# A change to a kernel

A Trainium2 kernel in Tile. Each change is traced through the code before it is run; then its result is given, and at the end why.

## The inputs

From the reference program:

~~~python
kernel_name = 'mk_seq_postln_d1_jaxref_r8_c759ae'
_drawn_inputs = setup_inputs
def setup_inputs(seed: int=0):
    np.random.seed(seed)
    _w = jnp.asarray
    def _L0_attn_setup():
        import jax, jax.numpy as jnp
        import numpy as np
        D_MODEL = 128
        N_HEADS = 16
        WINDOW = 32
        SEQ = 512
        BATCH = 1
        NEG_INF = -1e+30
        key = jax.random.key(seed)
        ks = jax.random.split(key, 5)
        scale = 0.02
        inp = {'x': jax.random.normal(ks[0], (BATCH, SEQ, D_MODEL), jnp.float32)}
        for i, name in enumerate(['Wq', 'Wk', 'Wv', 'Wo']):
            inp[name] = jax.random.normal(ks[1 + i], (D_MODEL, D_MODEL), jnp.float32) * scale
        for name in ['bq', 'bk', 'bv', 'bo']:
            inp[name] = jnp.zeros((D_MODEL,), jnp.float32)
        return inp
    _L0_attn_in = _L0_attn_setup()
    def _L0_ffn_setup():
        import jax, jax.numpy as jnp
        import numpy as np
        B, S, D, E, F, TOP_K = (4, 256, 128, 8, 512, 2)
        key = jax.random.key(seed)
        k0, k1, k2, k3 = jax.random.split(key, 4)
        init = lambda k, shape, fan: (jax.random.normal(k, shape, jnp.float32) / np.sqrt(fan)).astype(jnp.float32)
        return {'x': jax.random.normal(k0, (B, S, D), jnp.float32), 'gate_w': init(k1, (D, E), D), 'w1': init(k2, (E, D, F), D), 'b1': jnp.zeros((E, F), jnp.float32), 'w2': init(k3, (E, F, D), F), 'b2': jnp.zeros((E, D), jnp.float32)}
    _L0_ffn_in = _L0_ffn_setup()
    _d = {'L0_attn_x': _L0_attn_in['x'], 'L0_attn_Wq': _L0_attn_in['Wq'], 'L0_attn_bq': _L0_attn_in['bq'], 'L0_attn_Wk': _L0_attn_in['Wk'], 'L0_attn_bk': _L0_attn_in['bk'], 'L0_attn_Wv': _L0_attn_in['Wv'], 'L0_attn_bv': _L0_attn_in['bv'], 'L0_attn_Wo': _L0_attn_in['Wo'], 'L0_attn_bo': _L0_attn_in['bo'], 'L0_ffn_gate_w': _L0_ffn_in['gate_w'], 'L0_ffn_w1': _L0_ffn_in['w1'], 'L0_ffn_b1': _L0_ffn_in['b1'], 'L0_ffn_w2': _L0_ffn_in['w2'], 'L0_ffn_b2': _L0_ffn_in['b2']}
    _x0 = _d['L0_attn_x']
    _d['L0_attn_x'] = jax.random.normal(jax.random.fold_in(jax.random.key(seed), 1), (32, 256, 128), dtype=_x0.dtype)
    del _x0
    return _d
def setup_inputs(seed=0):
    import zlib
    import numpy as np
    out = dict(_drawn_inputs(seed))
    spreads = {'L0_attn_bq': (0.0, 0.8),
     'L0_attn_bk': (0.0, 0.8),
     'L0_attn_bv': (0.0, 0.1),
     'L0_attn_bo': (0.0, 0.1),
     'L0_ffn_b1': (0.0, 0.1),
     'L0_ffn_b2': (0.0, 0.1)}
    factors = {'L0_attn_Wq': 7.801, 'L0_attn_Wk': 7.443}
    for name, (base, spread) in spreads.items():
        noise = np.random.default_rng([zlib.crc32(name.encode()), seed]).standard_normal(out[name].shape)
        drawn = base * np.exp(spread * noise) if base else spread * noise
        out[name] = jnp.asarray(drawn.astype(out[name].dtype))
    for name, factor in factors.items():
        out[name] = (out[name] * factor).astype(out[name].dtype)
    return out
~~~

## The kernel

This version passes the check below. Parts that the changes do not touch are left out, as marked.

~~~python
# ... lines 1 to 3 stand in the diff
import concourse.tile as tile
from concourse import mybir
from concourse.bass import ts
from concourse.masks import make_identity
from concourse._compat import with_exitstack
F32 = mybir.dt.float32
# ... lines 10 to 15 stand in the diff
AX = mybir.AxisListType
PSUM = bass.MemoryType.PSUM
P = 128
TB = 512
NT = TB // P
W = 32
NEG = -1.0e30
# ... lines 23 to 83 stand in the diff
    tc: tile.TileContext,
    x: bass.AP,
    Wq: bass.AP,
    bq: bass.AP,
    Wk: bass.AP,
    bk: bass.AP,
    Wv: bass.AP,
    bv: bass.AP,
    Wo: bass.AP,
    bo: bass.AP,
# ... lines 94 to 99 left out
):
    nc = tc.nc
    B, S, D = x.shape
    E, _, F = w1.shape
    H = 16
    HD = D // H
    HG = P // W
    NG = H // HG
    NB = S // W
    NBLK = B * S // TB
    FC = F // P
    DE = D + E
    WC = F + FC * D + FC + D
    SCALE = 1.0 / math.sqrt(HD)
    xf = x.rearrange("b s d -> (b s) d").rearrange("(n j p) d -> n p j d", j=NT, p=P)
    of = out.rearrange("b s d -> (b s) d").rearrange("(n j p) d -> n p j d", j=NT, p=P)
    const = ctx.enter_context(tc.tile_pool(name="const", bufs=1))
    io = ctx.enter_context(tc.tile_pool(name="io", bufs=3))
    p1 = ctx.enter_context(tc.tile_pool(name="p1", bufs=1))
    p2 = ctx.enter_context(tc.tile_pool(name="p2", bufs=2))
    p3 = ctx.enter_context(tc.tile_pool(name="p3", bufs=3))
    small = ctx.enter_context(tc.tile_pool(name="small", bufs=3))
    keep = ctx.enter_context(tc.tile_pool(name="keep", bufs=1))
    wpool = ctx.enter_context(tc.tile_pool(name="wpool", bufs=6))
    dram = ctx.enter_context(tc.tile_pool(name="dram", bufs=1, space=bass.MemoryType.DRAM))
# ... lines 125 to 128 left out
    segs = []
    for n in SEGMENTS:
        R = n * TB // P + 2
        nt = E * R + E
# ... lines 133 to 138 left out
    seg_of = [g for g in segs for _ in range(g["n"])]
    assert len(seg_of) == NBLK
    xt = {}
    def load_x(i):
        xt[i] = io.tile([P, NT, D], F32, tag="x", name=f"x_{i}")
        nc.sync.dma_start(xt[i], xf[i])
    load_x(0)
    NR = E * FC + 4
    rows = const.tile([NR, P], F32, name="rows")
    nc.scalar.dma_start(rows[0 : E * FC, :], b1.rearrange("e (c f) -> (e c) f", f=P))
    for n, src in enumerate((bq, bk, bv, bo)):
# ... lines 150 to 156 left out
    for t, src in ((wq_sb, Wq), (wk_sb, Wk), (wv_sb, Wv), (wog[:, 0:D], Wo), (gate_sb, gate_w)):
        nc.sync.dma_start(t, src)
    wcat = dram.tile([E, P, WC], F32, name="wcat")
# ... lines 160 to 179 left out
    qmask = const.tile([P, HG], F32, name="qmask")
# ... lines 181 to 191 left out
    bq_c, bk_c, bv_c, bo_c = (biases[:, E * FC + n : E * FC + n + 1] for n in range(4))
    bqm = const.tile([P, HG], F32, name="bqm")
# ... lines 194 to 278 left out
    for g in segs:
# ... lines 280 to 282 left out
        base = const.tile([P, E + 1], F32, name=f"base_{g['first']}")
# ... lines 284 to 286 left out
        done = const.tile([1, E + 1], F32, name=f"done_{g['first']}")
        nc.gpsimd.iota(done, pattern=[[g["R"] // 2, E + 1]], base=0, channel_multiplier=0,
                       allow_small_or_imprecise_dtypes=True)
        g["done"] = done
    bank = ps_y.tile([P, 2 * 2 * P], F32, name="bank")
    xT_bank = bank[:, 0 : 2 * P]
    y_bank = bank[:, 2 * P :].rearrange("p (n d) -> p n d", d=D)
    issued = {}
    def apart(engine, dma, others, reason):
        if issued.get(engine) in others:
            engine.nop()
        ins = issued[engine] = dma()
        for o in others:
            tc.declare_no_dep(ins.ins, o.ins, reason=reason)
        return ins
# ... lines 302 to 318 stand in the diff
        nc.tensor.matmul(t[:, 0, :], wq_sb, d["xT"], start=True, stop=True)
        nc.tensor.matmul(t[:, 1, :], wk_sb, d["xT"], start=True, stop=True)
        for j in range(NT):
            nc.tensor.matmul(
                t[:, 2 + j // 2, (j % 2) * DE : (j % 2 + 1) * DE], d["xT"][:, ts(j, P)], wvg,
# ... lines 324 to 346 stand in the diff
    def v_in(i, h):
        nc.sync.dma_start(
            v_bds[i % 2][h * W : (h + 1) * W, :, h * W : (h + 1) * W],
            st[i]["vd"][:, h * W : (h + 1) * W].rearrange("(n k) c -> k n c", k=W),
        )
    def x_bias(i):
        vx = st[i]["vx"]
        xb = p2.tile([P, NT, DE], F32, tag="xb", name=f"xb_{i}")
        nc.gpsimd.tensor_tensor(xb[:, :, 0:D], xt[i], bcast(brow[:, 0:D], 1, NT), ALU.add)
        nc.gpsimd.tensor_tensor(
            xb[:, :, D:DE], vx[:, :, D:DE], bcast(brow[:, D:DE], 1, NT), ALU.add
        )
        st[i]["xb"] = xb
    def scores(i, u):
# ... lines 361 to 368 left out
        for n in range(NB):
            t0 = u * S + n * W
            for g in range(NG):
                rows_g = slice(g * W, (g + 1) * W)
                if n == 0:
                    keys = bcast(d["kT"][rows_g, t0 : t0 + W], 1, 2)
                else:
                    keys = d["kT"][rows_g, t0 - W : t0 + W]
# ... lines 377 to 382 left out
    def greatest(i, u, half):
        d = st[i]
        d["mx", u, half] = small.tile([P, 2 * NB], F32, tag="mx", name=f"mx_{i}_{u}_{half}")
        src = d["s_ps", u][:, 2 * half : 2 * half + 2].rearrange("p g n k -> p (g n) k")
        nc.vector.tensor_reduce(d["mx", u, half], src, AX.X, ALU.max)
    def less_max(i, u, half):
        d = st[i]
        gs = slice(2 * half, 2 * half + 2)
        nc.vector.tensor_tensor(
            d["s", u][:, gs].rearrange("p g n k -> p (g n) k"),
            d["s_ps", u][:, gs].rearrange("p g n k -> p (g n) k"),
            bcast(d["mx", u, half], 2, 2 * W), ALU.subtract,
        )
    def exps(i, u, half):
        s = st[i]["s", u][:, 2 * half : 2 * half + 2].rearrange("p g n k -> p (g n k)")
        nc.scalar.activation(s, s, AF.Exp, scale=SCALE)
    def transposed(i, u, half):
        gs = slice(2 * half, 2 * half + 2)
        if half == 0:
            st[i]["pT", u] = p1.tile([P, NG, NB * 2 * W], F32, tag="pT", name=f"pT_{i}_{u}")
        nc.vector.transpose(
            st[i]["pT", u][:, gs].rearrange("p g k -> p (g k)"),
            st[i]["s", u][:, gs].rearrange("p g n k -> p (g n k)"),
        )
    def weighted(i, u):
        d = st[i]
        a = ps([P, 2, S], f"a_ps_{i}_{u}")
        pT = d["pT", u]
# ... lines 411 to 416 left out
                )
        for n in range(NB):
            v = v_bds[i % 2][:, u * NB + n, :].rearrange("p (c g) -> p g c", g=NG)
            for g in range(NG):
                cols = min(2 * W, S - n * W)
                nc.tensor.matmul(
                    a[g * W : (g + 1) * W, 0, n * W : n * W + cols], v[:, g],
                    pT[:, g, (2 * n + 1) * W : (2 * n + 1) * W + cols],
                    start=False, stop=(n == NB - 1), skip_group_check=True,
                )
# ... lines 427 to 433 stand in the diff
    def scaled(i, u):
        aT = p1.tile([P, S], F32, tag="aT", name=f"aT_{i}_{u}")
        nc.vector.tensor_tensor(aT, st[i]["a", u][:, 0, :], st[i]["r", u], ALU.mult)
        st[i]["aT", u] = aT
    def output(i, u):
        d = st[i]
        t = ps([P, 2, DE], f"o_ps_{i}_{u}")
        for j in range(2):
            nc.tensor.matmul(t[:, j, :], d["aT", u][:, ts(j, P)], wog, start=True, stop=True)
        d["o", u] = t
    def residual(i, u):
# ... lines 445 to 451 stand in the diff
        for j in range(n):
            nc.vector.bn_stats(bn[:, j, :], src[:, j, 0:D])
            nc.vector.bn_aggr(mv[:, j, :], bn[:, j, :])
        return mv
    def root(mv, n, name):
        rstd = small.tile([P, n], F32, tag="rstd", name=f"rstd_{name}")
        nc.gpsimd.tensor_scalar(rstd, mv[:, :, 1], EPS, None, ALU.add)
        nc.gpsimd.tensor_tensor(rstd, rstd, minus_half[:, 0:n], ALU.pow)
        return rstd
    def rooted(i, u):
        st[i]["rstd", u] = root(st[i]["mv", u], 2, f"a{i}_{u}")
    def normed(i, u):
        d = st[i]
        if u == 0:
            d["x1"] = keep.tile([P, NT, D], F32, name=f"x1_{i}")
            d["lg"] = small.tile([P, NT, E], F32, tag="lg", name=f"lg_{i}")
        js = slice(2 * u, 2 * u + 2)
        xr, mv, rstd = d["xr", u], d["mv", u], d["rstd", u]
# ... lines 470 to 480 stand in the diff
        d = st[i]
        full = [P, NT, E]
        lg = d["lg"]
        kk = tiny(i, [P, 2, NT, E], "kk")
        def first_of_greatest(vals, n):
            m = tiny(i, [P, NT], f"m{n}")
            nc.vector.tensor_reduce(m, vals, AX.X, ALU.max)
            k = kk[:, n - 1]
            nc.vector.tensor_tensor(k, vals, bcast(m, 2, E), ALU.is_equal)
# ... lines 490 to 502 left out
        d.update(kk=kk, mb=mb, gap=gap)
    def ranks(i):
        mb = st[i]["mb"]
        r_ps = ps([P, NT + 1, E], f"r_ps_{i}")
        nc.tensor.matmul(
            r_ps[:, 0:NT, :], cnt_w[:, 0, :], mb, start=True, stop=False, skip_group_check=True
        )
        for j in range(NT):
            nc.tensor.matmul(
                r_ps[:, j + 1 : NT + 1, :], cnt_w[:, 1, :], bcast(mb[:, j, :], 1, NT - j),
                start=False, stop=(j == NT - 1), skip_group_check=True,
            )
        st[i]["r_ps"] = r_ps
    def place(i):
# ... lines 517 to 525 left out
        rows = keep.tile([P, 2, NT], I32, name=f"rows_{i}")
# ... lines 527 to 529 left out
    def scatter(i, j, n):
        d, g = st[i], seg_of[i]
        ins = apart(
            nc.gpsimd,
            lambda: nc.gpsimd.indirect_dma_start(
                g["xs"], bass.IndirectOffsetOnAxis(ap=d["rows"][:, n, j : j + 1], axis=0),
                d["x1"][:, j, :], None,
            ),
            g["scatters"] + g["reads"], "rows of their own",
        )
        g["scatters"] = g["scatters"] + [ins]
        d["scattered"] = g["scatters"]
    def share(i):
# ... lines 543 to 552 stand in the diff
        d, g = st[i], seg_of[i]
        rows = P if last else 2 * P
        m = d["m"][last]
        row = [1, E + 1]
        q = tiny(i, row, "q")
        shift = (rows - 1) / (2 * rows)
        nc.vector.tensor_scalar(
            q, g["base"][0:1], 1.0 / rows, shift if last else -shift, ALU.mult, ALU.add
        )
# ... lines 562 to 565 left out
            nc.vector.scalar_tensor_tensor(a, g["done"], -2.0, q, ALU.mult, ALU.add)
        else:
            nc.vector.tensor_tensor(a, q, g["done"], ALU.subtract)
# ... lines 569 to 580 left out
        sel = tiny(i, [1, 2, RMAX], f"sel{int(last)}", I32)
# ... lines 582 to 590 left out
        if last:
            tail = tiny(i, [1, E], "tail", I32)
            nc.vector.tensor_copy(tail, g["base"][0:1, 0:E])
            for e in range(E):
                r = nc.values_load(
                    tail[0:1, e : e + 1], engines=[SP], min_val=0, max_val=(g["nt"] - 1) * P,
                    skip_runtime_bounds_check_because="counts of a segment's tokens bound it",
                )
                ins = apart(
                    nc.sync, lambda: nc.sync.dma_start(g["xs"][bass.ds(r, P), :], zero_t),
                    g["scatters"] + g["reads"], "rows after all tokens of the expert",
                )
                g["scatters"] = g["scatters"] + [ins]
            d["scattered"] = g["scatters"]
        else:
            dn = tiny(i, row, "dn")
            nc.vector.tensor_tensor(dn, a, c, ALU.subtract)
            nc.vector.tensor_scalar(dn, dn, float(m), 0.0, ALU.add, ALU.max)
            nc.vector.tensor_tensor(dn, dn, a, ALU.min)
# ... lines 610 to 651 stand in the diff
        for c in range(2):
            f = ts(2 * half + c, P)
            if p["k"] == 2:
                nc.tensor.matmul(h_ps[:, c, :], p["ws"][0][:, f], p["xT"], start=True, stop=True)
                continue
            for n in range(p["nt"]):
                nc.tensor.matmul(
                    h_ps[:, c, ts(n, P)], p["ws"][n][:, f], p["xT"][:, ts(n, P)],
                    start=True, stop=True,
                )
    def gelu(p, half):
        if half == 0:
            p["h"] = p2.tile([P, FC, 2 * P], F32, tag="h", name=f"h_{p['name']}")
        for c in range(2):
            b = F + FC * D + 2 * half + c
            if p["k"] == 2:
                parts = [(slice(0, 2 * P), p["ws"][0])]
            else:
                parts = [(slice(n * P, (n + 1) * P), p["ws"][n]) for n in range(p["nt"])]
            for cols, w in parts:
                nc.scalar.activation(
                    p["h"][:, 2 * half + c, cols], p["h_ps"][half][:, c, cols], AF.Gelu,
                    bias=w[:, b : b + 1],
                )
    def down(p):
        y_ps = y_bank
        for n in range(p["nt"]):
            for c in range(FC):
                nc.tensor.matmul(
                    y_ps[:, n, :], p["h"][:, c, ts(n, P)],
                    p["ws"][n][:, F + c * D : F + (c + 1) * D],
                    start=(c == 0), stop=(c == FC - 1),
                )
        p["y_ps"] = y_ps
# ... lines 686 to 698 left out
    def stored(p, n):
        g, k = seg_of[p["i"]], p["k"]
        dst = g["ys"].rearrange("(t k p) d -> t p k d", k=k, p=P)[bass.ds(p["ids"][n], 1)]
        ins = apart(
# ... lines 703 to 708 left out
        )
        g["writes"].append(ins)
    def gather(i, j, n):
        d, g = st[i], seg_of[i]
        if (j, n) == (0, 0):
            d["yg"] = p2.tile([P, NT, 2, D], F32, tag="yg", name=f"yg_{i}")
        ins = nc.gpsimd.indirect_dma_start(
            d["yg"][:, j, n, :].bitcast(I32), None, g["ys"],
            bass.IndirectOffsetOnAxis(ap=d["rows"][:, n, j : j + 1], axis=0),
# ... lines 718 to 772 stand in the diff
        n = i - g["first"] + 1
        m = certain(n) - certain(n - 1)
# ... lines 775 to 879 stand in the diff
    "L0_ffn_w2", "L0_ffn_b2",
]
def kernel(**inputs):
    import numpy as _np
    import concourse.bacc as _bacc
    import concourse.tile as _tile
    from concourse import mybir as _mybir
    from concourse.bass_utils import run_bass_kernel_spmd as _run
    nc = _bacc.Bacc("TRN2", target_bir_lowering=False, num_devices=1)
    arrays, args = {}, []
    for name in _INS:
# ... lines 891 to 893 left out
        args.append(nc.dram_tensor(f"in_{name}_dram", a.shape, dt, kind="ExternalInput").ap())
    shape = tuple(inputs["L0_attn_x"].shape)
    args.append(nc.dram_tensor("out_0_dram", shape, _mybir.dt.float32, kind="ExternalOutput").ap())
# ... lines 897 to 900 left out
~~~

## The check

Each version is built for the chip and then run in the instruction-level simulator with its race detector on. The run must end, and the outputs must be finite and agree with the reference within bounds. A version can fail by a data race, a semaphore race, a deadlock, NaN or inf, wrong values, a read of memory that it has not written, or a refusal by the build. The simulator fills memory that was never written with NaN and refuses most reads of bytes that still belong to an earlier tile. Tile gives a tile its slot at its first write; tiles of one tag take their slots in the order in which the code first writes them, while other ready work may be reordered; a deadlock over slots is found when the kernel is built.

## Change 1, to the kernel above

~~~diff
--- before.py
+++ after.py
@@ -1,3 +1,4 @@
+import heapq
 import math
 from contextlib import ExitStack
 import concourse.bass as bass
@@ -10,6 +11,10 @@
 BF16 = mybir.dt.bfloat16
 I32 = mybir.dt.int32
 SP = mybir.EngineType.SP
+PE = mybir.EngineType.PE
+ACT = mybir.EngineType.Activation
+DVE = mybir.EngineType.DVE
+POOL = mybir.EngineType.Pool
 AFTER = mybir.DependencyInfo(mybir.DependencyClass.Sync, mybir.DependencyReason.DATA)
 AF = mybir.ActivationFunctionType
 ALU = mybir.AluOpType
@@ -23,61 +28,86 @@
 EPS = 1e-5
 RMAX = 21
 SEGMENTS = (8, 5, 3)
-UNIT = 18.27
-WHEN = dict(
-    load_x=-73.35,
-    x_transposed=-24.07,
-    project=-8.8,
-    projected=-7.0,
-    v_out=-4.32,
-    v_in=9.25,
-    x_bias=7.59,
-    scores=-3.61,
-    greatest=(2.5, 2.58),
-    less_max=(3.7, 4.56),
-    exps=(5.77, 6.72),
-    transposed=(7.8, 11.23),
-)
-THEN = dict(
-    weighted=2.24,
-    inverse=4.49,
-    scaled=6.3,
-    output=7.0,
-    residual=8.59,
-    rooted=11.6,
-    normed=13.38,
-    choose=13.5,
-    ranks=13.85,
-    place=15.29,
-    share=15.33,
-)
-SELECT = (-0.75, 8.68)
-SCATTER = (3.79, -2.93, 3.57, 20.66, 24.44, 15.22, 18.18, 15.6)
-GATHER = (2.67, 6.1, 8.85, 3.96, 11.68, 14.76, 14.3, 14.31)
-SLOTS = (5.5, 9.5, 13.42)
-PAIR = dict(
-    fetch=-12.77,
-    rows_transposed=-0.96,
-    up=(0.0, 0.6),
-    gelu=(1.82, 3.71),
-    down=4.4,
-    finish=5.82,
-    stored=(8.2, 7.2),
-)
-READY = 6.0
-AFTER_END = 4.54
-COMBINE = dict(
-    weigh=3.64,
-    summed=3.87,
-    conclude=10.49,
-    put_out=11.38,
-)
+RMAX = 21
+UNIT = 17.0
+DUE = dict(pair=0.0, down=0.0, fetch=-5.0, gather=20.0, scatter=0.0, project=-8.0, final=20.0, select=0.0, choose=0.0, then=0.0)
+SWITCH = 2.0
+ROUND_DUE = 36.0
 ROUND = 1.5 * 2.0**23
 def bcast(ap, axis, n):
     ap = ap.unsqueeze(axis)
     shape = list(ap.shape)
     shape[axis] = n
     return ap.to_broadcast(shape)
+class Plan:
+    LATENCY = {PE: 0.3, ACT: 0.15, DVE: 0.06, POOL: 0.15, SP: 0.05}
+    def __init__(self, **units):
+        self.free = dict(units)
+        self.stages, self.by_key = [], {}
+    def add(self, key, costs, run, needs=(), due=0.0, takes=(), gives=(), table=None, wait=0.0):
+        g = dict(
+            key=key, costs=costs, run=run, needs=list(needs), due=due, takes=takes, gives=gives,
+            table=table, wait=wait, n=len(self.stages), then=[],
+        )
+        self.stages.append(g)
+        self.by_key[key] = g
+    def order(self):
+        for g in self.stages:
+            g["missing"] = len(g["needs"])
+            for k in g["needs"]:
+                self.by_key[k]["then"].append(g)
+        engines = {e: None for g in self.stages for e in g["costs"]}
+        idle, ready = dict.fromkeys(engines, True), {e: [] for e in engines}
+        coming, out, table, count = [], [], None, 0
+        def later(t, what, x):
+            nonlocal count
+            count += 1
+            heapq.heappush(coming, (t, count, what, x))
+        for g in self.stages:
+            if not g["needs"]:
+                later(0.0, "ready", g)
+        while coming:
+            now = coming[0][0]
+            while coming and coming[0][0] <= now:
+                _, _, what, x = heapq.heappop(coming)
+                if what == "idle":
+                    idle[x] = True
+                elif what == "ready":
+                    for e in x["costs"]:
+                        ready[e].append(x)
+                else:
+                    for b in x["gives"]:
+                        self.free[b] += 1
+                    for g in x["then"]:
+                        g["missing"] -= 1
+                        if not g["missing"]:
+                            later(now, "ready", g)
+            for e in engines:
+                if not idle[e]:
+                    continue
+                best = None
+                for g in ready[e]:
+                    if all(self.free[b] >= g["takes"].count(b) for b in g["takes"]):
+                        at = g["due"] + SWITCH * (e is ACT and g["table"] not in (None, table))
+                        if best is None or (at, g["n"]) < best[0]:
+                            best = (at, g["n"]), g
+                if best is None:
+                    continue
+                g = best[1]
+                for o in g["costs"]:
+                    ready[o].remove(g)
+                for b in g["takes"]:
+                    self.free[b] -= 1
+                cost = g["costs"][e]
+                if e is ACT and g["table"] not in (None, table):
+                    cost, table = cost + 1.28, g["table"]
+                out.append((now, g, e))
+                idle[e] = False
+                later(now + cost, "idle", e)
+                later(now + cost + self.LATENCY[e] + g["wait"], "end", g)
+        stuck = {g["key"]: g["takes"] for r in ready.values() for g in r}
+        assert len(out) == len(self.stages), (stuck, self.free)
+        return out
 @with_exitstack
 def attention_moe_kernel(
     ctx: ExitStack,
@@ -302,17 +332,17 @@
     def after(ins, others, reason):
         for o in others:
             tc.add_manual_dep(ins.ins, o.ins.name, AFTER, reason=reason)
-    events = []
-    def at(t, f, *args):
-        events.append((t, len(events), f, args))
+    def copy(engine, out, in_):
+        nc.scalar.copy(out, in_) if engine is ACT else nc.vector.tensor_copy(out, in_)
     st = [dict() for _ in range(NBLK)]
     def x_transposed(i):
         t = ps([P, TB], f"x_ps_{i}")
         for j in range(NT):
             nc.tensor.transpose(t[:, ts(j, P)], xt[i][:, j, :], idn)
-        xT = p1.tile([P, TB], F32, tag="xT", name=f"xT_{i}")
-        nc.scalar.copy(xT, t)
-        st[i]["xT"] = xT
+        st[i]["x_ps"] = t
+    def x_copied(i, engine):
+        st[i]["xT"] = p1.tile([P, TB], F32, tag="xT", name=f"xT_{i}")
+        copy(engine, st[i]["xT"], st[i]["x_ps"])
     def project(i):
         d = st[i]
         t = ps_s.tile([P, NG, TB], F32, tag="s", name=f"qkv_ps_{i}")
@@ -324,23 +354,30 @@
                 start=True, stop=True,
             )
         d["qkv"] = t
-    def projected(i):
-        d = st[i]
-        t = d["qkv"]
-        q_bd = p1.tile([P, TB // W, HG, W], F32, tag="q_bd", name=f"q_bd_{i}")
-        for h in range(HG):
-            nc.scalar.activation(
-                q_bd[:, :, h, :], t[:, 0, :].rearrange("p (n q) -> p n q", q=W), AF.Identity,
-                bias=bqm[:, h : h + 1], scale=qmask[:, h : h + 1],
-            )
-        kT = p1.tile([P, TB], F32, tag="kT", name=f"kT_{i}")
-        nc.vector.tensor_scalar(kT, t[:, 1, :], bk_c, None, ALU.add)
-        vx = p1.tile([P, NT, DE], F32, tag="vx", name=f"vx_{i}")
-        nc.scalar.copy(
-            vx.rearrange("p (a b) c -> p a b c", b=2),
-            t[:, 2:4, 0 : 2 * DE].rearrange("p a (b c) -> p a b c", c=DE),
-        )
-        d.update(q_bd=q_bd, kT=kT, vx=vx)
+    def q_spread(i, h, engine):
+        d = st[i]
+        if "q_bd" not in d:
+            d["q_bd"] = p1.tile([P, TB // W, HG, W], F32, tag="q_bd", name=f"q_bd_{i}")
+        out = d["q_bd"][:, :, h, :]
+        in_ = d["qkv"][:, 0, :].rearrange("p (n q) -> p n q", q=W)
+        bias, scale = bqm[:, h : h + 1], qmask[:, h : h + 1]
+        if engine is ACT:
+            nc.scalar.activation(out, in_, AF.Identity, bias=bias, scale=scale)
+        else:
+            nc.vector.tensor_scalar(out, in_, scale, bias, ALU.mult, ALU.add)
+    def k_biased(i, engine):
+        kT = st[i]["kT"] = p1.tile([P, TB], F32, tag="kT", name=f"kT_{i}")
+        in_ = st[i]["qkv"][:, 1, :]
+        if engine is ACT:
+            nc.scalar.activation(kT, in_, AF.Identity, bias=bk_c)
+        else:
+            nc.vector.tensor_scalar(kT, in_, bk_c, None, ALU.add)
+    def v_copied(i, engine):
+        vx = st[i]["vx"] = p1.tile([P, NT, DE], F32, tag="vx", name=f"vx_{i}")
+        copy(
+            engine, vx.rearrange("p (a b) c -> p a b c", b=2),
+            st[i]["qkv"][:, 2:4, 0 : 2 * DE].rearrange("p a (b c) -> p a b c", c=DE),
+        )
     def v_out(i):
         vd = st[i]["vd"] = dram.tile([TB, D], F32, name=f"vd_{i}")
         nc.sync.dma_start(vd.rearrange("(j p) c -> p j c", p=P), st[i]["vx"][:, :, 0:D])
@@ -427,7 +464,6 @@
         d["a", u] = a
     def inverse(i, u):
         r = p2.tile([P, S], F32, tag="r", name=f"r_{i}_{u}")
-        nc.scalar.preload_act_table_set("natural_log_exp_and_others")
         nc.scalar.activation(r, st[i]["a", u][:, 1, :], AF.Ln)
         nc.scalar.activation(r, r, AF.Exp, scale=-1.0)
         st[i]["r", u] = r
@@ -445,7 +481,9 @@
         d = st[i]
         xr = p2.tile([P, 2, DE], F32, tag="xr", name=f"xr_{i}_{u}")
         nc.vector.tensor_tensor(xr, d["o", u], d["xb"][:, 2 * u : 2 * u + 2], ALU.add)
-        d["xr", u], d["mv", u] = xr, moments(xr, 2, f"a{i}_{u}")
+        d["xr", u] = xr
+    def measured(i, u):
+        st[i]["mv", u] = moments(st[i]["xr", u], 2, f"a{i}_{u}")
     def moments(src, n, name):
         bn = small.tile([P, n, 6], F32, tag="bn", name=f"bn_{name}")
         mv = small.tile([P, n, 2], F32, tag="mv", name=f"mv_{name}")
@@ -470,11 +508,20 @@
         nmr = small.tile([P, 2], F32, tag="nmr", name=f"nmr_{i}_{u}")
         nc.vector.scalar_tensor_tensor(nmr, mv[:, :, 0], -1.0, rstd, ALU.mult, ALU.mult)
         nc.vector.tensor_tensor(d["lg"][:, js, :], xr[:, :, D:DE], bcast(rstd, 2, E), ALU.mult)
+        d["nmr", u] = nmr
+    def applied(i, u, engine):
+        d = st[i]
+        xr, mv, rstd, nmr = (d[k, u] for k in ("xr", "mv", "rstd", "nmr"))
         for j in range(2):
-            nc.scalar.activation(
-                d["x1"][:, 2 * u + j, :], xr[:, j, 0:D], AF.Identity,
-                bias=nmr[:, j : j + 1], scale=rstd[:, j : j + 1],
-            )
+            out, in_ = d["x1"][:, 2 * u + j, :], xr[:, j, 0:D]
+            if engine is ACT:
+                nc.scalar.activation(
+                    out, in_, AF.Identity, bias=nmr[:, j : j + 1], scale=rstd[:, j : j + 1]
+                )
+            else:
+                nc.vector.tensor_scalar(
+                    out, in_, mv[:, j, 0:1], rstd[:, j : j + 1], ALU.subtract, ALU.mult
+                )
     def tiny(i, shape, tag, dtype=F32):
         return small.tile(shape, dtype, tag=tag, name=f"{tag}_{i}")
     def choose(i):
@@ -543,10 +590,13 @@
         d = st[i]
         th = tiny(i, [P, NT], "th")
         nc.scalar.activation(th, d["gap"], AF.Tanh, scale=0.5)
+        d["th"] = th
+    def shared(i):
+        th = st[i]["th"]
         c = keep.tile([P, NT, 2], F32, name=f"c_{i}")
         nc.vector.tensor_scalar(c[:, :, 0], th, 0.5, 0.5, ALU.mult, ALU.add)
         nc.vector.tensor_scalar(c[:, :, 1], th, -0.5, 0.5, ALU.mult, ALU.add)
-        d["c"] = c
+        st[i]["c"] = c
     def certain(n):
         return max(0, (n * 2 * TB - E * (2 * P - 1) + 2 * P - 1) // (2 * P))
     def select(i, last):
@@ -610,42 +660,41 @@
             nd = const.tile(row, F32, name=f"done_{i}_next")
             nc.vector.tensor_tensor(nd, dn, g["done"], ALU.add)
             g["done"] = nd
-    def fetch(p):
+    def fetch(p, n):
         i, g, sel = p["i"], seg_of[p["i"]], st[p["i"]]["sel"][p["k"] == 1]
-        d = st[i]
-        p["ws"], p["ids"] = [], []
-        xg = p3.tile([P, 2, D], F32, tag="xg", name=f"xg_{p['name']}")
-        p["xg"] = xg
-        k = p["k"]
-        for n, r in enumerate(p["rs"]):
-            e = nc.values_load(
-                sel[0:1, 0, r : r + 1], engines=[SP], min_val=0, max_val=E - 1,
-                skip_runtime_bounds_check_because="at most seven comparisons are summed",
-            )
-            w = wpool.tile([P, WC], F32, tag="w", name=f"w_{p['name']}_{n}")
-            nc.sync.dma_start(w, wcat[bass.ds(e, 1)].rearrange("o p f -> (o p) f"))
-            p["ws"] += [w] * k
-            t = nc.values_load(
-                sel[0:1, 1, r : r + 1], engines=[SP], min_val=0, max_val=g["nt"] // k - 1,
-                skip_runtime_bounds_check_because="counts of a segment's tokens bound it",
-            )
-            p["ids"].append(t)
-            src = g["xs"].rearrange("(t k p) d -> t p k d", k=k, p=P)[bass.ds(t, 1)]
-            ins = apart(
-                nc.sync,
-                lambda: nc.sync.dma_start(
-                    xg[:, n * k : (n + 1) * k, :], src.rearrange("o p k d -> (o p) k d")
-                ),
-                [o for o in g["scatters"] if o not in d["scattered"]], "later tokens",
-            )
-            after(ins, d["scattered"], "rows of the tile")
-            g["reads"].append(ins)
+        r, k = p["rs"][n], p["k"]
+        if n == 0:
+            p["xg"] = p3.tile([P, 2, D], F32, tag="xg", name=f"xg_{p['name']}")
+        e = nc.values_load(
+            sel[0:1, 0, r : r + 1], engines=[SP], min_val=0, max_val=E - 1,
+            skip_runtime_bounds_check_because="at most seven comparisons are summed",
+        )
+        w = wpool.tile([P, WC], F32, tag="w", name=f"w_{p['name']}_{n}")
+        nc.sync.dma_start(w, wcat[bass.ds(e, 1)].rearrange("o p f -> (o p) f"))
+        p["ws"] += [w] * k
+        t = nc.values_load(
+            sel[0:1, 1, r : r + 1], engines=[SP], min_val=0, max_val=g["nt"] // k - 1,
+            skip_runtime_bounds_check_because="counts of a segment's tokens bound it",
+        )
+        p["ids"].append(t)
+        src = g["xs"].rearrange("(t k p) d -> t p k d", k=k, p=P)[bass.ds(t, 1)]
+        known = st[i]["scattered"]
+        ins = apart(
+            nc.sync,
+            lambda: nc.sync.dma_start(
+                p["xg"][:, n * k : (n + 1) * k, :], src.rearrange("o p k d -> (o p) k d")
+            ),
+            [o for o in g["scatters"] if o not in known], "later tokens",
+        )
+        after(ins, known, "rows of the tile")
+        g["reads"].append(ins)
     def rows_transposed(p):
         t = xT_bank
         for n in range(p["nt"]):
             nc.tensor.transpose(t[:, ts(n, P)], p["xg"][:, n, :], idn)
+    def rows_copied(p, engine):
         p["xT"] = p3.tile([P, 2 * P], F32, tag="xTm", name=f"xTm_{p['name']}")
-        nc.scalar.copy(p["xT"][:, 0 : p["nt"] * P], t[:, 0 : p["nt"] * P])
+        copy(engine, p["xT"][:, 0 : p["nt"] * P], xT_bank[:, 0 : p["nt"] * P])
     def up(p, half):
         h_ps = ps_h.tile([P, 2, 2 * P], F32, tag="h", name=f"h_ps_{p['name']}_{half}")
         p["h_ps"][half] = h_ps
@@ -718,55 +767,123 @@
         )
         issued[nc.gpsimd] = ins
         after(ins, g["writes"], "rows of all tiles")
-    def weigh(i):
+    def weigh(i, engine):
         d = st[i]
         flat = d["yg"].rearrange("p j n d -> p (j n) d")
-        nc.gpsimd.tensor_tensor(
-            flat, flat, bcast(d["c"].rearrange("p j n -> p (j n)"), 2, D), ALU.mult
-        )
-    def summed(i):
-        d = st[i]
-        acc = p2.tile([P, NT, D], F32, tag="acc", name=f"acc_{i}")
-        nc.vector.tensor_tensor(acc, d["yg"][:, :, 0, :], d["yg"][:, :, 1, :], ALU.add)
-        nc.vector.tensor_tensor(acc, acc, d["x1"], ALU.add)
-        d["acc"], d["mvf"] = acc, moments(acc, NT, f"f{i}")
-    def conclude(i):
-        d = st[i]
-        acc, mv = d["acc"], d["mvf"]
-        rstd = root(mv, NT, f"f{i}")
-        o = io.tile([P, NT, D], F32, tag="o", name=f"o_{i}", bufs=2)
-        for j in range(NT):
-            nc.gpsimd.tensor_scalar(
-                o[:, j, :], acc[:, j, :], mv[:, j, 0:1], rstd[:, j : j + 1],
-                ALU.subtract, ALU.mult,
+        eng = nc.gpsimd if engine is POOL else nc.vector
+        eng.tensor_tensor(flat, flat, bcast(d["c"].rearrange("p j n -> p (j n)"), 2, D), ALU.mult)
+    def summed(i, engine):
+        d = st[i]
+        acc = d["acc"] = p2.tile([P, NT, D], F32, tag="acc", name=f"acc_{i}")
+        eng = nc.gpsimd if engine is POOL else nc.vector
+        eng.tensor_tensor(acc, d["yg"][:, :, 0, :], d["yg"][:, :, 1, :], ALU.add)
+    def last_moments(i):
+        d = st[i]
+        nc.vector.tensor_tensor(d["acc"], d["acc"], d["x1"], ALU.add)
+        d["mvf"] = moments(d["acc"], NT, f"f{i}")
+    def last_root(i):
+        st[i]["rstdf"] = root(st[i]["mvf"], NT, f"f{i}")
+    def last_bias(i):
+        d = st[i]
+        nmr = d["nmrf"] = small.tile([P, NT], F32, tag="nmrf", name=f"nmrf_{i}")
+        nc.vector.scalar_tensor_tensor(
+            nmr, d["mvf"][:, :, 0], -1.0, d["rstdf"], ALU.mult, ALU.mult
+        )
+    def conclude(i, j, engine):
+        d = st[i]
+        if "out" not in d:
+            d["out"] = io.tile([P, NT, D], F32, tag="o", name=f"o_{i}", bufs=2)
+        out, in_ = d["out"][:, j, :], d["acc"][:, j, :]
+        scale = d["rstdf"][:, j : j + 1]
+        if engine is ACT:
+            nc.scalar.activation(
+                out, in_, AF.Identity, bias=d["nmrf"][:, j : j + 1], scale=scale
             )
-        d["out"] = o
+        else:
+            eng = nc.gpsimd if engine is POOL else nc.vector
+            eng.tensor_scalar(out, in_, d["mvf"][:, j, 0:1], scale, ALU.subtract, ALU.mult)
     def put_out(i):
         nc.sync.dma_start(of[i], st[i]["out"])
+    plan = Plan(
+        s=1, m=1, h=2, xT_bank=1, y_bank=1,
+        x=3, xT=1, q_bd=1, kT=1, vx=1, v_bd=2, xb=2, sc=1, pT=1, r=2, aT=1, xr=2,
+        w=6, xg=3, xTm=3, hs=2, y=2, yg=2, acc=2, o=2,
+    )
+    add = plan.add
     for i in range(NBLK):
-        t0 = 2 * UNIT * i
+        t = 2 * UNIT * i
+        g = seg_of[i]
         if i:
-            at(t0 + WHEN["load_x"], load_x, i)
-        for f in (x_transposed, project, projected, v_out, x_bias):
-            at(t0 + WHEN[f.__name__], f, i)
+            add(("load_x", i), {SP: 0.39}, lambda i=i: load_x(i), due=t - 60, takes=("x",), wait=2.5)
+        tp = t + DUE["project"]
+        add(("x_transposed", i), {PE: 0.66}, lambda i=i: x_transposed(i),
+            [("load_x", i)] if i else [], tp, ("m", "xT"))
+        add(("x_copied", i), {ACT: 0.6, DVE: 0.7}, lambda e, i=i: x_copied(i, e),
+            [("x_transposed", i)], tp, (), ("m",))
+        add(("project", i), {PE: 2.65}, lambda i=i: project(i), [("x_copied", i)], tp, ("s",), ("xT",))
+        parts = [("q", i, h) for h in range(HG)]
         for h in range(HG):
-            at(t0 + WHEN["v_in"] + 0.3 * h, v_in, i, h)
+            add(("q", i, h), {ACT: 0.77, DVE: 0.77}, lambda e, i=i, h=h: q_spread(i, h, e),
+                [("project", i)], tp, ("q_bd",) if h == 0 else (), ())
+        for h in range(1, HG):
+            plan.by_key["q", i, h]["needs"].append(("q", i, 0))
+        add(("k", i), {DVE: 0.75, ACT: 0.65}, lambda e, i=i: k_biased(i, e),
+            [("project", i)], tp, ("kT",))
+        add(("v", i), {ACT: 0.61, DVE: 0.75}, lambda e, i=i: v_copied(i, e),
+            [("project", i)], tp, ("vx",))
+        parts += [("k", i), ("v", i)]
+        add(("spread", i), {SP: 0.0}, None, parts, tp, (), ("s",))
+        add(("v_out", i), {SP: 0.38}, lambda i=i: v_out(i), [("v", i)], tp, wait=2.2)
+        for h in range(HG):
+            add(("v_in", i, h), {SP: 0.48}, lambda i=i, h=h: v_in(i, h), [("v_out", i)], tp,
+                ("v_bd",) if h == 0 else (), wait=2.2)
+            if h:
+                plan.by_key["v_in", i, h]["needs"].append(("v_in", i, 0))
+        add(("x_bias", i), {POOL: 1.5}, lambda i=i: x_bias(i), [("v", i)], tp + 4, ("xb",), ("vx", "x"))
+        plan.by_key["x_bias", i]["needs"].append(("v_out", i))
         for u in range(2):
-            t = t0 + UNIT * u
-            at(t, scores, i, u)
+            ts_ = t + UNIT * u
+            k = (i, u)
+            add(("scores", *k), {PE: 2.35}, lambda k=k: scores(*k), [("spread", i)], ts_, ("s",),
+                ("q_bd", "kT") if u else ())
             for half in range(2):
-                for f in (greatest, less_max, exps, transposed):
-                    at(t + WHEN[f.__name__][half], f, i, u, half)
-            t += UNIT
-            for f in (weighted, inverse, scaled, output, residual, rooted, normed):
-                at(t + THEN[f.__name__], f, i, u)
-        for f in (choose, ranks, place, share):
-            at(t + THEN[f.__name__], f, i)
-        t += UNIT
-        for last in (False, True):
-            at(t + SELECT[last], select, i, last)
-        for n, s in enumerate(SCATTER):
-            at(t + s, scatter, i, n // 2, n % 2)
+                kh = (i, u, half)
+                add(("greatest", *kh), {DVE: 1.23}, lambda kh=kh: greatest(*kh), [("scores", *k)], ts_)
+                add(("less_max", *kh), {DVE: 1.23}, lambda kh=kh: less_max(*kh),
+                    [("greatest", *kh)] + [("less_max", i, u, 0)] * half, ts_,
+                    () if half else ("sc",), ("s",) if half else ())
+                add(("exps", *kh), {ACT: 1.04}, lambda kh=kh: exps(*kh), [("less_max", *kh)], ts_,
+                    table="exp")
+                add(("transposed", *kh), {DVE: 1.23}, lambda kh=kh: transposed(*kh),
+                    [("exps", *kh)] + [("transposed", i, u, 0)] * half, ts_,
+                    () if half else ("pT",), ("sc",) if half else ())
+            tw = ts_ + DUE["then"]
+            add(("weighted", *k), {PE: 2.2}, lambda k=k: weighted(*k),
+                [("transposed", *k, 1)] + [("v_in", i, h) for h in range(HG)], tw, ("m", "r", "aT"),
+                ("pT", "v_bd") if u else ("pT",))
+            add(("inverse", *k), {ACT: 0.8}, lambda k=k: inverse(*k), [("weighted", *k)], tw,
+                table="exp")
+            add(("scaled", *k), {DVE: 0.42}, lambda k=k: scaled(*k), [("inverse", *k)], tw, (),
+                ("m", "r"))
+            add(("output", *k), {PE: 0.47}, lambda k=k: output(*k), [("scaled", *k)], tw, ("m",), ("aT",))
+            add(("residual", *k), {DVE: 0.41}, lambda k=k: residual(*k),
+                [("output", *k), ("x_bias", i)], tw, ("xr",), ("m", "xb") if u else ("m",))
+            add(("measured", *k), {DVE: 0.92}, lambda k=k: measured(*k), [("residual", *k)], tw)
+            add(("rooted", *k), {POOL: 0.96}, lambda k=k: rooted(*k), [("measured", *k)], tw)
+            add(("normed", *k), {DVE: 0.34}, lambda k=k: normed(*k), [("rooted", *k)], tw)
+            add(("applied", *k), {ACT: 0.6, DVE: 0.7}, lambda e, k=k: applied(*k, e),
+                [("normed", *k)], tw, (), ("xr",))
+        td = tw + DUE["choose"]
+        add(("choose", i), {DVE: 2.3}, lambda i=i: choose(i), [("normed", i, 0), ("normed", i, 1)], td)
+        add(("ranks", i), {PE: 0.2}, lambda i=i: ranks(i), [("choose", i)], td, ("m",))
+        add(("place", i), {DVE: 1.0}, lambda i=i: place(i),
+            [("ranks", i)] + [("place", i - 1)] * (i > 0), td, (), ("m",))
+        add(("share", i), {ACT: 0.2}, lambda i=i: share(i), [("choose", i)], td + 10, table="gelu")
+        add(("shared", i), {DVE: 0.32}, lambda i=i: shared(i), [("share", i)], td + 10)
+        for j in range(NT):
+            for n in range(2):
+                add(("scatter", i, j, n), {POOL: 1.26}, lambda i=i, j=j, n=n: scatter(i, j, n),
+                    [("place", i), ("applied", i, j // 2)], td + DUE["scatter"], wait=1.8)
     pairs = []
     for i in range(NBLK):
         g = seg_of[i]
@@ -775,105 +892,95 @@
         rest = 2 * TB // P * n + E - 1 - 2 * certain(n) if n == g["n"] else 0
         assert max(m, rest) <= RMAX
         st[i].update(m={False: m, True: rest}, sel={})
+        t = 2 * UNIT * i + ROUND_DUE
+        last = [("place", i)]
+        for end, count in ((False, m), (True, rest)):
+            if count:
+                add(("select", i, end), {DVE: 2.6 if end else 2.1},
+                    lambda i=i, end=end: select(i, end), last, t + DUE["select"])
+                last = [("select", i, end)]
+        if last[0][0] == "select" and i + 1 < NBLK:
+            plan.by_key["place", i + 1]["needs"].append(last[0])
         rounds = [([r], 2) for r in range(m)]
         rounds += [(list(range(r, min(r + 2, rest))), 1) for r in range(0, rest, 2)]
-        for rs, k in rounds:
-            pairs.append(dict(
-                i=i, rs=rs, k=k, nt=len(rs) * k, name=f"{i}_{k}_{rs[0]}", h_ps={},
-                ready=UNIT * (2 * i + 4) + READY,
-            ))
-    events = [e for e in events if not (e[2] is select and st[e[3][0]]["m"][e[3][1]] == 0)]
-    slots = [UNIT * n + s for n in range(2 * NBLK + 2) for s in SLOTS]
-    slots += [slots[-1] + AFTER_END * (n + 1) for n in range(len(pairs))]
+        for n, (rs, k) in enumerate(rounds):
+            p = dict(i=i, rs=rs, k=k, nt=len(rs) * k, name=f"{i}_{k}_{rs[0]}", h_ps={}, ws=[], ids=[])
+            p["due"] = t + n * 2 * UNIT / max(5, len(rounds)) if i + 1 < NBLK else t + n * 4
+            pairs.append(p)
+    before = None
     for p in pairs:
-        while slots[0] < p["ready"]:
-            slots.pop(0)
-        t = p["t"] = slots.pop(0)
-        known = UNIT * (2 * p["i"] + 3) + max(SCATTER + SELECT) + 0.1
-        at(max(t + PAIR["fetch"], known), fetch, p)
-        at(t + PAIR["rows_transposed"], rows_transposed, p)
+        i, k, nt, name = p["i"], p["k"], p["nt"], p["name"]
+        due = p["due"] + DUE["pair"]
+        prev = lambda what: [(what, before["name"])] if before else []
+        scattered = [
+            ("scatter", b, j, n) for b in range(seg_of[i]["first"], i + 1)
+            for j in range(NT) for n in range(2)
+        ]
+        full = nt / 2
+        fetched = []
+        for n in range(len(p["rs"])):
+            first = [("fetch", before["name"], len(before["rs"]) - 1)] if before and n == 0 else fetched[-1:]
+            add(("fetch", name, n), {SP: 1.35}, lambda p=p, n=n: fetch(p, n),
+                [("select", i, k == 1)] + scattered + first, due + DUE["fetch"],
+                ("w", "xg") if n == 0 else ("w",), wait=3.5)
+            fetched.append(("fetch", name, n))
+        add(("rows_transposed", name), {PE: 0.33 * full}, lambda p=p: rows_transposed(p),
+            fetched + prev("rows_transposed"), due, ("xT_bank",), ("xg",))
+        add(("rows_copied", name), {ACT: 0.37, DVE: 0.42}, lambda e, p=p: rows_copied(p, e),
+            [("rows_transposed", name)], due, ("xTm",), ("xT_bank",))
         for half in range(2):
-            at(t + PAIR["up"][half], up, p, half)
-            at(t + PAIR["gelu"][half], gelu, p, half)
-        at(t + PAIR["down"], down, p)
-        at(t + PAIR["finish"], finish_pair, p)
+            last = [("up", name, 0)] if half else [(("up", before["name"], 1))] if before else []
+            add(("up", name, half), {PE: 0.9 * full}, lambda p=p, half=half: up(p, half),
+                [("rows_copied", name)] + last, due, ("h",), ("xTm",) if half else ())
+            add(("gelu", name, half), {ACT: 0.95 if k == 2 else 1.45 * full},
+                lambda p=p, half=half: gelu(p, half),
+                [("up", name, half)] + [("gelu", name, 0)] * half, due,
+                () if half else ("hs",), ("h",), table="gelu")
+        dd = due + DUE["down"]
+        add(("down", name), {PE: 1.8 * full}, lambda p=p: down(p),
+            [("gelu", name, 0), ("gelu", name, 1)] + prev("down"), dd, ("y_bank",), ("hs",))
+        add(("finish", name), {DVE: 0.42 if k == 2 else 0.57 * full}, lambda p=p: finish_pair(p),
+            [("down", name)], dd, ("y",), ("y_bank",) + ("w",) * len(p["rs"]))
         for n in range(len(p["rs"])):
-            at(t + PAIR["stored"][n], stored, p, n)
-    t_last = 0
-    for g in segs:
-        end = max(p["t"] for p in pairs if seg_of[p["i"]] is g) + PAIR["stored"][1] + 3
-        t = max(end, t_last)
-        for i in range(g["first"], g["first"] + g["n"]):
-            if t < UNIT * (2 * NBLK + 2):
-                u = math.ceil(t / UNIT)
-                u += u % 2
-                times = [UNIT * u + s for s in GATHER]
-            else:
-                times = [t + 1.3 * n for n in range(2 * NT)]
-            for n, s in enumerate(times):
-                at(s, gather, i, n // 2, n % 2)
-            for f in (weigh, summed, conclude, put_out):
-                at(times[-1] + COMBINE[f.__name__], f, i)
-            t = times[-1] + 1.0
-        t_last = t
-    needs = {
-        project: [x_transposed], projected: [project], v_out: [projected], x_bias: [projected],
-        scores: [projected], greatest: [scores], less_max: [greatest], exps: [less_max],
-        transposed: [exps], inverse: [weighted], scaled: [inverse], output: [scaled],
-        residual: [output, x_bias], rooted: [residual], normed: [rooted], ranks: [choose],
-        place: [ranks], share: [choose],
-    }
-    done = set()
-    def all_done(f, *keys):
-        for key in keys:
-            assert (f, *key) in done, (f.__name__, key)
-    halves = [(u, half) for u in range(2) for half in range(2)]
+            add(("stored", name, n), {SP: 0.36}, lambda p=p, n=n: stored(p, n),
+                [("finish", name)], dd, (), ("y",) if n + 1 == len(p["rs"]) else (), wait=2.2)
+            if n:
+                plan.by_key["stored", name, n]["needs"].append(("stored", name, n - 1))
+        before = p
+    for i in range(NBLK):
+        g = seg_of[i]
+        wrote = [
+            ("stored", p["name"], n) for p in pairs if seg_of[p["i"]] is g for n in range(len(p["rs"]))
+        ]
+        t = 2 * UNIT * (g["first"] + g["n"] + i - g["first"]) + DUE["gather"]
+        for n in range(2 * NT):
+            add(("gather", i, n), {POOL: 1.26}, lambda i=i, n=n: gather(i, n // 2, n % 2),
+                wrote + [("gather", i, 0)] * (n > 0) + [("gather", i - 1, 7)] * (i > 0 and n == 0),
+                t, ("yg",) if n == 0 else (), wait=1.8)
+        tf = t + DUE["final"]
+        add(("weigh", i), {POOL: 1.9, DVE: 1.25}, lambda e, i=i: weigh(i, e),
+            [("gather", i, n) for n in range(2 * NT)] + [("shared", i)], tf)
+        add(("summed", i), {POOL: 1.27, DVE: 0.68}, lambda e, i=i: summed(i, e), [("weigh", i)], tf,
+            ("acc",), ("yg",))
+        add(("last_moments", i), {DVE: 2.5}, lambda i=i: last_moments(i), [("summed", i)], tf)
+        add(("last_root", i), {POOL: 1.31}, lambda i=i: last_root(i), [("last_moments", i)], tf)
+        add(("last_bias", i), {DVE: 0.16}, lambda i=i: last_bias(i), [("last_root", i)], tf)
+        for j in range(NT):
+            add(("conclude", i, j), {ACT: 0.3, DVE: 0.34, POOL: 0.79},
+                lambda e, i=i, j=j: conclude(i, j, e),
+                [("last_bias", i)] + [("conclude", i, 0)] * (j > 0), tf,
+                ("o",) if j == 0 else (), ())
+        add(("put_out", i), {SP: 0.39}, lambda i=i: put_out(i), [("conclude", i, j) for j in range(NT)],
+            tf, (), ("o", "acc"), wait=2.2)
+    table = None
     with tc.manual_schedule():
-        for _, _, f, args in sorted(events, key=lambda e: e[:2]):
-            a = args if isinstance(args[0], int) else (args[0]["name"], *args[1:])
-            for g in needs.get(f, ()):
-                all_done(g, a[: 1 if g in (x_transposed, project, projected, x_bias) else 2])                     if g not in (greatest, less_max, exps) else all_done(g, a)
-            i = a[0]
-            if f is weighted:
-                all_done(transposed, (*a, 0), (*a, 1))
-                all_done(v_in, *((i, h) for h in range(HG)))
-            elif f is v_in:
-                all_done(v_out, (i,))
-                if i >= 2:
-                    all_done(weighted, (i - 2, 1))
-            elif f is choose:
-                all_done(normed, (i, 0), (i, 1))
-            elif f is select:
-                all_done(place, (i,))
-                assert (place, i + 1) not in done
-                if a[1] and st[i]["m"][False]:
-                    all_done(select, (i, False))
-            elif f is scatter:
-                all_done(place, (i,))
-            elif f is fetch:
-                p = args[0]
-                all_done(select, (p["i"], p["k"] == 1))
-                for b in range(seg_of[p["i"]]["first"], p["i"] + 1):
-                    all_done(scatter, *((b, j, n) for j in range(NT) for n in range(2)))
-            elif f is gather:
-                for p in pairs:
-                    if seg_of[p["i"]] is seg_of[i]:
-                        all_done(stored, *((p["name"], n) for n in range(len(p["rs"]))))
-            elif f is weigh:
-                all_done(gather, *((i, j, n) for j in range(NT) for n in range(2)))
-                all_done(share, (i,))
-            elif f is summed:
-                all_done(weigh, (i,))
-            elif f is conclude:
-                all_done(summed, (i,))
-            elif f is down:
-                all_done(gelu, (i, 0), (i, 1))
-            elif f is finish_pair:
-                all_done(down, (i,))
-            elif f is gelu:
-                all_done(up, a)
-            f(*args)
-            done.add((f, *a))
+        for _, g, engine in plan.order():
+            if engine is ACT and g["table"] not in (None, table):
+                table = g["table"]
+                if table == "exp":
+                    nc.scalar.preload_act_table_set("natural_log_exp_and_others")
+            if g["run"]:
+                g["run"](engine) if len(g["costs"]) > 1 else g["run"]()
 _INS = [
     "L0_attn_x", "L0_attn_Wq", "L0_attn_bq", "L0_attn_Wk", "L0_attn_bk", "L0_attn_Wv",
     "L0_attn_bv", "L0_attn_Wo", "L0_attn_bo", "L0_ffn_gate_w", "L0_ffn_w1", "L0_ffn_b1",
~~~

### Trace

1. Hunks in order.
- Header: `heapq`, engine names, and scalar constants replacing the fixed time tables; `UNIT = 17.0`.
- `Plan`: a list scheduler that counts tokens per buffer (`takes`, `gives`) and returns one emission order.
- `x_transposed`/`x_copied` and `projected` → `q_spread`, `k_biased`, `v_copied`: same tiles (`xT`, `q_bd`, `kT`, `vx`), engine chosen by the plan.
- `inverse` loses its table preload; `residual`/`measured` and `normed`/`applied` are split; so are `share`/`shared`.
- `fetch` works per `n`; `rows_copied` is split off and reads `xT_bank`.
- `weigh`, `summed`, `last_moments`, `last_root`, `last_bias`, `conclude`, with new tag `nmrf`.
- Main part: tokens `s, m, h, x, xT, ...`, stages with needs, then emission inside `tc.manual_schedule()`.

2. Operands of the new engine variants. `q_spread` on VectorE computes in·scale+bias from PSUM with two `[P,1]` fp32 scalars, the same as `Identity` with scale and bias. `applied` on VectorE computes (x−mean)·rstd, equal to the biased form. The GpSimd variants of `weigh`, `summed` and `conclude` touch `yg`, `acc`, `c`, `mvf`, `rstdf` and `out`, all SBUF; the skill says GpSimd has no PSUM port, and none is asked for. `nmrf` is written by `last_bias` before any ACT `conclude`, which needs it. These are legal.

3. Names. `p["ws"]=[]` and `p["ids"]=[]` are set at pair creation. `fetch(p,0)` creates `p["xg"]`, and n=1 follows through `fetched[-1:]`. `d["th"]` is set in `share` before `shared`. `q(0,0)` creates `q_bd` before h=1..3 through the added need. All names exist before use.

4. Tokens against pools. `xT`, `q_bd`, `kT`, `vx`, `pT`, `aT` sit in `p1` with bufs=1 and have token 1. `xb`, `r`, `xr`, `yg`, `acc` sit in `p2` with 2 and have 2. `w` is 6 in `wpool`, `xg` and `xTm` are 3 in `p3`, and `o` has bufs=2. `x=3` matches `io` with bufs=3 as a number, but block 0 needs a closer look: `load_x(0)` runs before the plan, and the stage is added only under `if i:`. So tile `x_0` occupies a slot without having taken a token, and `x_bias(0)` still gives `"x"`.
Question: does the plan then admit four x tiles into three slots?

5. Start of `order()`. Every `load_x` stage has no needs, so all are ready at 0. The token count is 3. SP picks by lowest due, `34*i - 60`:
- 0.00 `load_x(1)` (due −26), 3→2
- 0.39 `load_x(2)` (due 8), 2→1
- 0.78 `load_x(3)` (due 42), 1→0
No other SP stage is ready that early. So `x_3`, the fourth tile of the tag, is emitted with `x_0`, `x_1`, `x_2` live. Its DMA must wait for the release of `x_0`, whose last reader is `x_bias(0)`.

6. Does that wait close by itself? `x_bias(0)` runs on GpSimd and reads `xt[0]`, `vx` and `brow`. `vx` comes from `project(0)` and `v_copied(0)` on PE and ACT or VectorE, with none of them fed by an SP instruction behind `load_x(3)`. If each engine keeps its own emitted order and the others advance, `x_3` merely waits. A strict walk of the whole order would already stop here. The next trip decides the other case.

7. Times for block 0.
- `x_transposed(0)` 0, end 0.96; `x_copied(0)` on ACT, end 1.71; `project(0)` 1.71, end 4.66.
- ACT takes `q(0,0)`, VectorE takes `k` then `v` at 5.41, and `v` ends 6.22.
- `v_out(0)` 6.22, end 6.22+0.38+0.05+2.2 = 8.85.
- At 8.85 SP emits `v_in(0,0)`, end 8.85+0.48+0.05+2.2 = 11.58. `x_bias(0)` also starts at 8.85 on GpSimd, end 8.85+1.5+0.15 = 10.50.
- At 10.50 the `x` token returns, 0→1. SP has been idle since 9.33, and `v_in(0,1..3)` are not ready, because each needs `("v_in", i, 0)`, which ends at 11.58. SP's only candidates are the loads, so `load_x(4)` is emitted at 10.50.
- `v_in(0,1)`, `(0,2)`, `(0,3)` follow at 11.58, 12.06, 12.54.
SP's order is therefore `v_in(0,0)`, `load_x(4)`, `v_in(0,1..3)`.

8. What `load_x(4)` awaits. `x_3` has taken the slot of `x_0`. `x_4` needs the earliest of `x_1`, `x_2`, `x_3` to be released. `x_1` is released only after `x_bias(1)`, which reads `vx_1`, written by `v_copied(1)` from `project(1)`; `x_2` and `x_3` are used later still. So SP stands at `load_x(4)` until `project(1)` has run.

9. Where is `project(1)` on PE?
- `spread(0)` ends 7.32 and gives `s`; `scores(0,0)` takes it, end 9.97. VectorE: `greatest` twice to 12.43, `less_max` twice to about 15.0, giving `s`.
- At about 15.0 `scores(0,1)` (due 17) beats `project(1)` (due 26) and takes `s`.
- `exps(0,0,0)` ends near 16.2 with the table load, and `transposed(0,0,1)` ends near 18.8. Only then is `sc` returned, so `less_max(0,1,1)`, which gives `s` next, is later than 18.8.
- At about 18.8 `weighted(0,0)` has its needs: `transposed(0,0,1)` and the four `v_in(0,h)`, whose planned ends are at most 15.3. Its `m` token has been back since `x_copied(1)`.
So PE's order is `weighted(0,0)`, then later `project(1)`. Small shifts in these costs do not change it, since `s` cannot come free before `less_max(0,1,1)`.

10. The ring. `weighted(0,0)` reads `v_bds[0][:, u * NB + n, :]` over all partitions, so it waits for `v_in(0,1..3)`. Those stand behind `load_x(4)` on SP. `load_x(4)` waits for the release of `x_1`, hence `x_bias(1)`, hence `v_copied(1)`, hence `project(1)`, which stands behind `weighted(0,0)` on PE. Under `tc.manual_schedule()` each engine issues in the emitted order, so PE cannot pull `project(1)` forward, and a slot wait at the head of SP holds the DMAs issued after it. Could emission be reordered? It is wrapped in `tc.manual_schedule()`, and the plan exists to fix that order; nothing printed moves `v_in` ahead of `load_x(4)`.

11. Could the replaced version have met the same thing? It placed `load_x(3)` at 6·18.27−73.35 = 36.3, after `x_bias(0)` at 7.59, so at most three x tiles were live. The ring comes with the new token count.

12. Remaining places, briefly. The gather keeps `after(ins, g["writes"], ...)`, and its needs list every `stored` of the segment. `fetch` reads `st[i]["scattered"]` after `select` and all scatters. A dropped preload is re-issued in the emission loop on a switch to "exp". `xT_bank` and `y_bank` share one PSUM tile, and tile-level ordering covers engine pairs there. None of these comes earlier than the ring.

13. Weighing. The missing `x` token for block 0 lets a load be queued on SP ahead of the transfers its own slot depends on, and the cycle is fixed by the printed costs and dues. It should surface as a slot deadlock when the kernel is built, before any value is computed. The remaining doubt is how freely the builder reorders inside the manual schedule.

Verdict before the run: it deadlocks (chance of passing: 7 in 100).

### Result

The version deadlocked.

~~~text
DeadlockException: Deadlock detected!
Tile x_4_346 (needed by I-347, InstDMACopy from kernel.py::174) is waiting for a slot of tag 'x' of pool 'io' (bufs=3); all of that tag's slots are held by x_1_269, x_2_271, x_3_273.
If the tiles on a line above must be live at the same time, raise bufs= for their tag or give some of them another tag.
  line 1004, in kernel: with _tile.TileContext(nc) as tc:
~~~

## Trying a fix

Steps 4 to 10 found this: x_4 waits while x_1, x_2, x_3 hold the three slots of tag x in pool io, since x_0 took no token. Block 0's slot must be uncounted. Likewise, two xr and two acc tokens admit four mv or rstd tiles into three slots.

~~~diff
--- before.py
+++ after.py
@@ -487,5 +487,5 @@
     def moments(src, n, name):
         bn = small.tile([P, n, 6], F32, tag="bn", name=f"bn_{name}")
-        mv = small.tile([P, n, 2], F32, tag="mv", name=f"mv_{name}")
+        mv = small.tile([P, n, 2], F32, tag="mv", name=f"mv_{name}", bufs=4)
         for j in range(n):
             nc.vector.bn_stats(bn[:, j, :], src[:, j, 0:D])
@@ -493,5 +493,5 @@
         return mv
     def root(mv, n, name):
-        rstd = small.tile([P, n], F32, tag="rstd", name=f"rstd_{name}")
+        rstd = small.tile([P, n], F32, tag="rstd", name=f"rstd_{name}", bufs=4)
         nc.gpsimd.tensor_scalar(rstd, mv[:, :, 1], EPS, None, ALU.add)
         nc.gpsimd.tensor_tensor(rstd, rstd, minus_half[:, 0:n], ALU.pow)
@@ -807,5 +807,5 @@
     plan = Plan(
         s=1, m=1, h=2, xT_bank=1, y_bank=1,
-        x=3, xT=1, q_bd=1, kT=1, vx=1, v_bd=2, xb=2, sc=1, pT=1, r=2, aT=1, xr=2,
+        x=2, xT=1, q_bd=1, kT=1, vx=1, v_bd=2, xb=2, sc=1, pT=1, r=2, aT=1, xr=2,
         w=6, xg=3, xTm=3, hs=2, y=2, yg=2, acc=2, o=2,
     )
~~~

With two tokens left, load_x(3) follows x_bias(0) in the plan, whose give brings the total to three; every later load likewise follows the last reader of its slot. Four slots cover the mv and rstd tiles that xr and acc admit, at a few dozen bytes per partition. The order changes, and the uncounted small tags such as sel0, or a fault in the left-out lines that the first deadlock hid, remain the main risk. Chance of passing: 77 in 100.

The patched version passed the check.

The run confirms that the order built with `x=2` passes; the patched version was not run on a chip. That line cures the fault for the check and gives up no part of the change, only that each load from `load_x(3)` on could be queued before a slot was free for it. The `bufs=4` on `mv` and `rstd` is not proven: two `xr` and two `acc` tokens bound the live tiles at four, but no run showed four live, nor tested that hunk alone. It costs a little SBUF.

## Why change 1 failed

The rule to draw from the code and the message: under `manual_schedule` a load that waits for a slot must not stand on its queue before work that the slot's release depends on. Being emitted before the reader that frees its slot is not fatal alone: the fourth tile was emitted before `x_bias(0)` and still got its slot. The replaced kernel made the same early `load_x(0)`; its times protected it, with `load_x(3)` at 36.27 after `x_bias(0)` at 7.59.

On a chip. The build stops while the instructions are being ordered, so no program exists and nothing reaches a chip.

The trace in hindsight. Step 4 decided it, and steps 5 to 10 carried it to `load_x(4)`; the deciding steps 4, 5, 7 and 8 hold. The result settles step 6's doubt: the walk did not stop at `x_3`, which holds a slot. It also settles step 13's doubt, since the builder did not move the load out of the way. The full ring of step 10 rests on the plan's arithmetic; the message confirms only the waiting tile and the three holders. The patched version's pass agrees with the token count of step 4.

To carry over. When a fixed emission order is produced by counting tokens for pool slots, check that a tile written before the plan starts also takes a token, or that the starting count is lower by one for it. Otherwise the plan can put a load on a queue ahead of transfers that its own slot's release depends on.
